# A change to a kernel

A Trainium2 kernel in Tile for eight cores. Each change is traced through the code before it is run; then its result is given, and at the end why.

## The inputs

From the reference program:

~~~python
kernel_name = 'mk_flamingo_gated_d1_seqx_r8_480754'
~~~

The reference program's inputs, by name, type and shape, before any split over the cores:

~~~text
x: bfloat16 [2, 256, 128]
ctx_1024: bfloat16 [2, 512, 128]
g_xattn: bfloat16 [1]
g_ffn: bfloat16 [1]
L0_xattn_Wq1: bfloat16 [128, 512]
L0_xattn_Wk1: bfloat16 [128, 512]
L0_xattn_Wv1: bfloat16 [128, 512]
L0_xattn_Wk2: bfloat16 [128, 512]
L0_xattn_Wv2: bfloat16 [128, 512]
L0_xattn_Wo: bfloat16 [512, 128]
L0_xattn_bo: bfloat16 [128]
L0_ffn_gate_w: bfloat16 [128, 8]
L0_ffn_gate_b: bfloat16 [8]
L0_ffn_w1: bfloat16 [8, 128, 512]
L0_ffn_b1: bfloat16 [8, 512]
L0_ffn_w2: bfloat16 [8, 512, 128]
L0_ffn_b2: bfloat16 [8, 128]
L0_ffn_ws1: bfloat16 [128, 512]
L0_ffn_bs1: bfloat16 [512]
L0_ffn_ws2: bfloat16 [512, 128]
L0_ffn_bs2: bfloat16 [128]
~~~

## The kernel

This version passes the check below.

~~~python
import concourse.bass as bass
import concourse.tile as tile
from concourse import mybir
from concourse.libnrt import ArmIdentity
from concourse.kernels.custom_comms.operand import DstId, get_peer_info, remote_transfer
F32 = mybir.dt.float32
BF16 = mybir.dt.bfloat16
ALU = mybir.AluOpType
ACTF = mybir.ActivationFunctionType
AX = mybir.AxisListType
NARM = 256
PA_OF = {}
for _k in range(NARM):
    _a = ArmIdentity(_k, n=NARM)
    PA_OF[_k // 128, _a.logical] = _a.pa
def half_mask(mask, t):
    bits = [k for k in range(16) if mask >> k & 1]
    return sum(1 << k for k in bits[t::2])
def input_shard_spec():
    return {"x": ("core_a", None, None), "ctx_1024": ("core_a", None, None)}
def kernel(tc, ins, outs):
    nc = tc.nc
    out = outs[0]
    x, ctx = ins["x"], ins["ctx_1024"]
    W = lambda n: ins["L0_xattn_" + n]
    Fw = lambda n: ins["L0_ffn_" + n]
    with tc.sbuf_pool(name="sb", bufs=1) as sb, tc.psum_pool(name="ps", bufs=1) as ps, tc.manual_schedule():
        cnt = [0]
        def T(shape, dt, name):
            cnt[0] += 1
            return sb.tile(shape, dt, name=f"{name}_{cnt[0]}")
        def P(k, shape, dt=F32):
            cnt[0] += 1
            return ps.tile(shape, dt, name=f"p{cnt[0]}", tag=f"b{k}")
        xk = T([128, 2, 128], BF16, "xk")
        cx = T([128, 4, 128], BF16, "cx")
        wq = T([128, 512], BF16, "wq")
        wk1 = T([128, 512], BF16, "wk1")
        wk2 = T([128, 512], BF16, "wk2")
        wv1 = T([128, 512], BF16, "wv1")
        wv2 = T([128, 512], BF16, "wv2")
        wo = T([128, 4, 128], BF16, "wo")
        xr = T([64, 128], BF16, "xr")
        gg = T([128, 2], BF16, "gg")
        bo = T([64, 128], BF16, "bo")
        gw = T([128, 8], BF16, "gw")
        gb = T([128, 8], BF16, "gb")
        b1 = T([128, 512], BF16, "b1")
        b2 = T([128, 128], BF16, "b2")
        w1 = T([128, 9, 512], BF16, "w1")
        w2 = T([128, 9, 4, 128], BF16, "w2")
        nc.sync.dma_start(out=xk[:], in_=x[0, :, :].rearrange("(p t) d -> p t d", t=2))
        nc.scalar.dma_start(out=wk1[:], in_=W("Wk1")[:, :])
        nc.sync.dma_start(out=wk2[:], in_=W("Wk2")[:, :])
        nc.scalar.dma_start(out=cx[:], in_=ctx[0, :, :].rearrange("(p t) d -> p t d", t=4))
        nc.sync.dma_start(out=wq[:], in_=W("Wq1")[:, :])
        nc.sync.dma_start(out=wv1[:], in_=W("Wv1")[:, :])
        nc.sync.dma_start(out=wv2[:], in_=W("Wv2")[:, :])
        nc.sync.dma_start(out=bo[:], in_=W("bo")[:].partition_broadcast(64))
        nc.sync.dma_start(out=wo[:], in_=W("Wo")[:, :].rearrange("(i p) d -> p i d", p=128))
        nc.sync.dma_start(out=w1[:, 0:8, :], in_=Fw("w1")[:, :, :].rearrange("e d h -> d e h"))
        nc.sync.dma_start(out=w1[:, 8, :], in_=Fw("ws1")[:, :])
        zz = T([128, 128], BF16, "zz")
        nc.gpsimd.memset(zz[:], 0.0)
        ident = T([128, 128], BF16, "ident")
        nc.gpsimd.memset(ident[:], 0.0)
        nc.gpsimd.affine_select(out=ident[:], in_=ident[:], compare_op=ALU.not_equal, fill=1.0,
                                base=0, pattern=[[-1, 128]], channel_multiplier=1)
        junk = T([128, 1], F32, "junk")
        nc.scalar.preload_act_table_set("natural_log_exp_and_others")
        qz = T([128, 4, 2, 64], BF16, "qz")
        for hh in range(2):
            nc.vector.memset(qz[64 * (1 - hh):64 * (2 - hh), :, hh, :], 0.0)
        eps = T([128, 1], F32, "eps")
        nc.vector.memset(eps[:], 1e-5)
        onec = T([128, 1], BF16, "onec")
        nc.vector.memset(onec[:], 1.0)
        wvz = T([128, 2, 2, 4, 2, 64], BF16, "wvz")
        xrbc = T([128, 128], F32, "xrbc")
        zT = T([128, 128], BF16, "zT")
        comb = T([128, 128], BF16, "comb")
        combT = T([128, 128], BF16, "combT")
        nc.vector.memset(xrbc[64:128, :], 0.0)
        nc.vector.memset(zT[:, 64:128], 0.0)
        nc.vector.memset(combT[:, 64:128], 0.0)
        nc.vector.memset(comb[:], 0.0)
        onef = T([128, 128], F32, "onef")
        nc.vector.memset(onef[:], 1.0)
        blk = T([128, 128], BF16, "blk")
        nc.vector.memset(blk[:], 0.0)
        nc.vector.memset(blk[0:64, 0:64], 1.0)
        nc.vector.memset(blk[64:128, 64:128], 1.0)
        O = T([128, 4, 128], BF16, "O")
        nc.vector.memset(O[:, :, 64:128], 0.0)
        id2 = T([128, 64], F32, "id2")
        id2t = T([128, 64], F32, "id2t")
        IND = T([128, 9, 64], BF16, "IND")
        nc.vector.tensor_copy(out=IND[:, 0, :], in_=ident[:, 8:9].to_broadcast([128, 64]))
        nc.vector.tensor_copy(out=IND[:, 1:9, :], in_=ident[:, 0:8].unsqueeze(2).to_broadcast([128, 8, 64]))
        nc.vector.tensor_tensor(out=id2[:], in0=ident[:, 0:64], in1=ident[:, 64:128], op=ALU.add)
        jv = nc.vector.partition_id() % 4
        nc.gpsimd.dma_start(out=gg[:, 0:1], in_=ins["g_xattn"][:].partition_broadcast(128))
        nc.gpsimd.dma_start(out=gg[:, 1:2], in_=ins["g_ffn"][:].partition_broadcast(128))
        pw = P(4, [128, 512])
        def warm(n, cols=512):
            for _ in range(n):
                nc.tensor.matmul(pw[:, 0:cols], lhsT=zz[:], rhs=zz[:, 0:1].to_broadcast([128, cols]), start=True, stop=True)
        def tpe(k, src, n):
            p = P(k, [128, n, 128], BF16)
            for i in range(n):
                nc.tensor.transpose(p[:, i, :], src(i), ident[:])
            return p
        warm(6)
        st = T([128, 2, 6], F32, "st")
        mv = T([128, 2, 2], F32, "mv")
        rs = T([128, 2], F32, "rs")
        lv = T([128, 2], F32, "lv")
        xn = T([128, 2, 128], BF16, "xn")
        for t in range(2):
            nc.vector.bn_stats(out=st[:, t, :], in_=xk[:, t, :])
        for t in range(2):
            nc.vector.bn_aggr(out=mv[:, t, :], in_=st[:, t, :])
        nc.scalar.activation(out=lv[:], in_=mv[:, :, 1], func=ACTF.Ln, bias=eps[:])
        nc.scalar.activation(out=rs[:], in_=lv[:], func=ACTF.Exp, scale=-0.5)
        for t in range(2):
            nc.vector.tensor_scalar(out=xn[:, t, :], in0=xk[:, t, :], scalar1=mv[:, t, 0:1], scalar2=rs[:, t:t + 1],
                                    op0=ALU.subtract, op1=ALU.mult)
        jg = nc.gpsimd.partition_id() % 4
        nc.gpsimd.dma_start(out=xr[:], in_=x[0, bass.ds(jg * 64, 64), :].rearrange("(u t) d -> t u d", t=2))
        nc.gpsimd.memset(gb[:], 0.0)
        nc.gpsimd.memset(b2[:], 0.0)
        nc.gpsimd.memset(b1[:], 0.0)
        for hh in range(2):
            for s in range(2):
                nc.gpsimd.memset(wvz[:, s, hh, :, 1 - hh, :], 0.0)
        nc.sync.dma_start(out=b1[0:8, :], in_=Fw("b1")[:, :])
        nc.sync.dma_start(out=b1[8:9, :], in_=Fw("bs1")[:].unsqueeze(0))
        nc.sync.dma_start(out=gw[:], in_=Fw("gate_w")[:, :])
        nc.sync.dma_start(out=gb[0:1, :], in_=Fw("gate_b")[:].unsqueeze(0))
        nc.sync.dma_start(out=w2[:, 8, :, :], in_=Fw("ws2")[:, :].rearrange("(p c) d -> p c d", c=4))
        nc.sync.dma_start(out=w2[:, 0:8, :, :], in_=Fw("w2")[:, :, :].rearrange("e (p c) d -> p e c d", c=4))
        nc.sync.dma_start(out=b2[0:8, :], in_=Fw("b2")[:, :])
        nc.sync.dma_start(out=b2[8:9, :], in_=Fw("bs2")[:].unsqueeze(0))
        for s, wv in enumerate((wv1, wv2)):
            for hh in range(2):
                nc.gpsimd.tensor_copy(out=wvz[:, s, hh, :, hh, :], in_=wv[:].rearrange("p (i h d) -> p i h d", i=4, h=2)[:, :, hh, :])
        cxT = T([128, 4, 128], BF16, "cxT")
        xnT = T([128, 2, 128], BF16, "xnT")
        Q = T([128, 2, 512], BF16, "Q")
        eg = T([128, 2], F32, "eg")
        tgf = T([128, 2], F32, "tgf")
        tg, tf = tgf[:, 0:1], tgf[:, 1:2]
        tfh = T([128, 1], F32, "tfh")
        xrb = T([64, 128], F32, "xrb")
        keysT = [xnT[:, 0, :], xnT[:, 1, :]] + [cxT[:, t, :] for t in range(4)]
        keysN = [xn[:, 0, :], xn[:, 1, :]] + [cx[:, t, :] for t in range(4)]
        GR = ((0, 2), (2, 1), (3, 1))
        pe = [T([128, 6, 128], BF16, f"pe{i}") for i in range(4)]
        X = [T([128, 2, 128], BF16, f"X{i}") for i in range(4)]
        rc = T([128, 4], F32, "rc")
        dg = T([128, 4, 64], BF16, "dg")
        rl = T([128, 4, 64], F32, "rl")
        pX, pO, pL, pB, pSs, pR = {}, {}, {}, {}, {}, {}
        dgm = T([128, 4, 128], BF16, "dgm")
        safe = [False]
        units = [(0, (0, 1)), (0, (2, 3, 4, 5)), (1, (0, 1)), (1, (2, 3, 4, 5)), (2, (0, 1)), (2, (2, 3, 4, 5)), (3, (0, 1, 2)), (3, (3, 4, 5))]
        GI = (0, 0, 1, 2)
        def smm(k):
            i, cs = units[k]
            pS = P((3, 0, 1, 4, 2, 3, 0, 1)[k], [128, len(cs), 128])
            for z, c in enumerate(cs):
                nc.tensor.matmul(pS[:, z, :], lhsT=keysT[c], rhs=Q[:, 0 if c < 2 else 1, i * 128:(i + 1) * 128],
                                 start=z == 0, stop=False if safe[0] else z == len(cs) - 1)
                if safe[0]:
                    nc.tensor.matmul(pS[:, z, :], lhsT=allo[:], rhs=dgm[:, i, :], start=False, stop=z == len(cs) - 1)
            nc.scalar.activation(out=pe[i][:, cs[0]:cs[-1] + 1, :], in_=pS[:], func=ACTF.Exp)
        xqT = T([128, 2, 32], BF16, "xqT")
        wkT = [T([128, 4, 128], BF16, f"wkT{s}") for s in range(2)]
        half = lambda hh: slice(64 * hh, 64 * hh + 64)
        p1 = tpe(0, lambda i: wk1[:, i * 128:(i + 1) * 128], 4)
        p2 = tpe(1, lambda i: wk2[:, i * 128:(i + 1) * 128], 4)
        p3a = tpe(2, lambda i: cx[:, i, :], 2)
        p4 = tpe(3, lambda i: xn[:, i, :], 2)
        nc.scalar.copy(out=wkT[0][:], in_=p1[:])
        nc.scalar.copy(out=wkT[1][:], in_=p2[:])
        nc.scalar.activation(out=eg[:], in_=gg[:], func=ACTF.Exp, scale=-2.0)
        nc.vector.tensor_copy(out=cxT[:, 0:2, :], in_=p3a[:])
        nc.vector.tensor_copy(out=xqT[:], in_=p4[:, :, bass.ds(jv * 32, 32)])
        nc.vector.tensor_copy(out=xnT[:], in_=p4[:])
        p3b = tpe(6, lambda i: cx[:, 2 + i, :], 2)
        nc.scalar.copy(out=cxT[:, 2:4, :], in_=p3b[:])
        nc.vector.tensor_scalar(out=eg[:], in0=eg[:], scalar1=1.0, scalar2=None, op0=ALU.add)
        IS = ((0,), (1,), (2, 3))
        def qmm(b):
            js = IS[b]
            pq = []
            for hh in range(2):
                p = P(((5, 0), (4, 1), (7, 2))[b][hh], [128, len(js), 64])
                for z, i in enumerate(js):
                    nc.tensor.matmul(p[:, z, :], lhsT=wq[:, i * 128:(i + 1) * 128], rhs=xqT[:].rearrange("p t u -> p (t u)"),
                                     start=True, stop=True)
                pq.append(p)
            isl = slice(js[0], js[-1] + 1)
            nc.scalar.activation(out=qz[half(1), isl, 1, :], in_=pq[1][half(1), :, :], func=ACTF.Copy, scale=0.125)
            return lambda: nc.vector.tensor_scalar(out=qz[half(0), isl, 0, :], in0=pq[0][half(0), :, :], scalar1=0.125, scalar2=None, op0=ALU.mult)
        qcopies = {}
        def q2mm(b):
            js = IS[b]
            for s in range(2):
                pQ = P(((5, 0), (4, 1), (2, 3))[b][s], [128, len(js), 2, 64])
                for z, i in enumerate(js):
                    nc.tensor.matmul(pQ[:, z, :, :], lhsT=wkT[s][:, i, :], rhs=qz[:, i, :, :], start=True, stop=True)
                qcopies[b, s] = lambda s=s, pQ=pQ: (nc.vector.tensor_copy if s == 0 or b == 2 else nc.scalar.copy)(
                    out=Q[:, s, 128 * js[0]:128 * js[-1] + 128], in_=pQ[:].rearrange("p i h n -> p (i h n)"))
                if b < 2:
                    qcopies[b, s]()
        qmm(0)()
        nc.vector.reciprocal(out=eg[:], in_=eg[:])
        qmm(1)()
        q3 = qmm(2)
        nc.vector.tensor_scalar(out=tgf[:], in0=eg[:], scalar1=2.0, scalar2=-1.0, op0=ALU.mult, op1=ALU.add)
        q2mm(0); q2mm(1)
        nc.vector.tensor_scalar(out=tfh[:], in0=tf, scalar1=0.5, scalar2=None, op0=ALU.mult)
        nc.vector.tensor_copy(out=comb[:, 8:9], in_=tf)
        q3()
        smm(0); smm(1); smm(2); smm(3)
        q2mm(2)
        qcopies[2, 0]()
        xrb0 = T([64, 128], F32, "xrb0")
        nc.gpsimd.tensor_scalar(out=xrb0[:], in0=bo[:], scalar1=tg[0:64, :], scalar2=None, op0=ALU.mult)
        nc.gpsimd.tensor_tensor(out=xrb[:], in0=xrb0[:], in1=xr[:], op=ALU.add)
        nc.gpsimd.tensor_scalar(out=id2t[:], in0=id2[:], scalar1=tg, scalar2=None, op0=ALU.mult)
        ws = [T([128, 4, 64 >> k], F32, f"ws{k}") for k in range(7)]
        for k in range(7):
            src = wo if k == 0 else ws[k - 1]
            nc.gpsimd.tensor_tensor(out=ws[k][:], in0=src[:, :, 0:64 >> k], in1=src[:, :, 64 >> k:128 >> k], op=ALU.add)
        wm = T([128, 4], BF16, "wm")
        nc.gpsimd.tensor_scalar(out=wm[:], in0=ws[6][:, :, 0], scalar1=-1.0 / 128, scalar2=None, op0=ALU.mult)
        allo = T([128, 128], BF16, "allo")
        nc.gpsimd.memset(allo[:], 1.0)
        iot = T([128, 8], F32, "iot")
        nc.gpsimd.iota(iot[:], pattern=[[1, 8]], base=0, channel_multiplier=0, allow_small_or_imprecise_dtypes=True)
        M = [T([128, 3, 64], BF16, f"M{u}") for u in range(6)]
        for u in range(6):
            nc.gpsimd.memset(M[u][:, (2 if 0 < u < 4 else 1):3, :], 0.0)
        every = T([32, 8, 2, 128], BF16, "every")
        nc.gpsimd.memset(every[:], 0.0)
        str_ = T([64, 6], F32, "str")
        mvr = T([64, 2], F32, "mvr")
        cl = T([128, 4], F32, "cl")
        def check():
            nc.vector.tensor_scalar(out=cl[:], in0=rc[:], scalar1=1e-15, scalar2=1e15, op0=ALU.max, op1=ALU.min)
            nc.vector.tensor_tensor(out=cl[:], in0=cl[:], in1=rc[:], op=ALU.is_equal)
        def checksum():
            p = P(1, [128, 4])
            nc.tensor.matmul(p[:], lhsT=onef[:], rhs=cl[:], start=True, stop=True)
            with nc.allow_low_precision(reason="integer counts up to 512 are exact"):
                nc.vector.tensor_reduce(out=flag[:], in_=p[0:1, :], axis=AX.X, op=ALU.add)
        def lmm(k):
            i, cs = units[k]
            g = GI[i]
            i0, n = GR[g]
            if i == i0 and cs[0] == 0:
                pL[g] = P((5, 5, 4)[g], [128, n])
            for c in cs:
                nc.tensor.matmul(pL[g][:, i - i0:i - i0 + 1], lhsT=pe[i][:, c, :], rhs=onec[:],
                                 start=c == 0 and i == i0, stop=c == 5 and i == i0 + n - 1)
        def xmm(k):
            i, cs = units[k]
            for c in cs:
                if c in (0, 2):
                    pX[i, c // 2] = P({(3, 2): 0, (2, 2): 2}.get((i, c), (7, 6)[c // 2]), [128, 128])
                nc.tensor.matmul(pX[i, 0 if c < 2 else 1][:], lhsT=keysN[c], rhs=pe[i][:, c, :],
                                 start=c in (0, 2), stop=c in (1, 5))
        def xcopy(i, s, eng):
            (nc.scalar.copy if eng == "a" else nc.vector.tensor_copy)(out=X[i][:, s, :], in_=pX[i, s][:])
        def recip(g):
            i0, n = GR[g]
            nc.vector.reciprocal(out=rc[:, i0:i0 + n], in_=pL[g][:])
        def diag(g):
            i0, n = GR[g]
            nc.vector.tensor_tensor(out=dg[:, i0:i0 + n, :], in0=id2t[:].unsqueeze(1).to_broadcast([128, n, 64]),
                                    in1=rc[:, i0:i0 + n].unsqueeze(2).to_broadcast([128, n, 64]), op=ALU.mult)
        def bmm(g):
            i0, n = GR[g]
            pB[g] = P((3, 5, 4)[g], [128, n, 64])
            nc.tensor.matmul(pB[g][:], lhsT=blk[:], rhs=dg[:, i0:i0 + n, :], start=True, stop=True)
        def rlcopy(g, eng):
            i0, n = GR[g]
            (nc.scalar.copy if eng == "a" else nc.vector.tensor_copy)(out=rl[:, i0:i0 + n, :], in_=pB[g][:])
        def omm(g):
            i0, n = GR[g]
            pO[g] = P((2, 6, 1)[g], [128, n, 64])
            for s in range(2):
                for ii in range(n):
                    for hh in range(2):
                        nc.tensor.matmul(pO[g][:, ii, :], lhsT=wvz[:, s, hh, i0 + ii, :, :].rearrange("p h d -> p (h d)"),
                                         rhs=X[i0 + ii][:, s, hh * 64:(hh + 1) * 64],
                                         start=s == 0 and ii == 0 and hh == 0, stop=s == 1 and ii == n - 1 and hh == 1)
        def onorm(g):
            i0, n = GR[g]
            nc.vector.tensor_tensor(out=O[:, i0:i0 + n, 0:64], in0=pO[g][:], in1=rl[:, i0:i0 + n, :], op=ALU.mult)
        def rtmm(g):
            i0, n = GR[g]
            if g == 0:
                pR[1] = P(5, [128, 64])
                nc.tensor.matmul(pR[1][:], lhsT=xrbc[:], rhs=id2[:], start=True, stop=False)
            for i in range(i0, i0 + n):
                nc.tensor.matmul(pR[1][:], lhsT=wm[:, i:i + 1].to_broadcast([128, 128]), rhs=O[:, i, 0:64], start=False, stop=False)
                nc.tensor.matmul(pR[1][:], lhsT=wo[:, i, :], rhs=O[:, i, 0:64], start=False, stop=i == 3)
        def rmm(g):
            i0, n = GR[g]
            if g == 0:
                pR[0] = P(7, [128, 128])
            for i in range(i0, i0 + n):
                nc.tensor.matmul(pR[0][:], lhsT=O[:, i, :], rhs=wo[:, i, :], start=i == 0, stop=i == 3)
        y = T([64, 128], BF16, "y")
        flag = T([1, 1], mybir.dt.int32, "flag")
        pwd = {}
        def warm(n, cols=512):
            for _ in range(n):
                nc.tensor.matmul(pwd[0][:, 0:cols], lhsT=zz[:], rhs=zz[:, 0:1].to_broadcast([128, cols]), start=True, stop=True)
        def run():
            if safe[0]:
                nc.scalar.preload_act_table_set("natural_log_exp_and_others")
            if safe[0]:
                smm(0); smm(1); smm(2); smm(3)
            lmm(0); xmm(0); xcopy(0, 0, "v")
            if not safe[0]:
                qcopies[2, 1]()
            smm(4)
            lmm(1); xmm(1); xcopy(0, 1, "v")
            smm(5); lmm(2); xmm(2); xcopy(1, 0, "v")
            if not safe[0]:
                nc.vector.bn_stats(out=str_[:], in_=xrb[:])
            smm(6); lmm(3); recip(0); xmm(3); xcopy(1, 1, "v"); diag(0)
            if not safe[0]:
                nc.vector.bn_aggr(out=mvr[:], in_=str_[:])
            smm(7); lmm(4); xmm(4); xcopy(2, 0, "v")
            lmm(5); recip(1); xmm(5); xcopy(2, 1, "a"); diag(1)
            bmm(0); rlcopy(0, "a")
            if not safe[0]:
                nc.vector.tensor_scalar(out=xrbc[0:64, :], in0=xrb[:], scalar1=mvr[:, 0:1], scalar2=None, op0=ALU.subtract)
            lmm(6); xmm(6); xcopy(3, 0, "a")
            lmm(7); recip(2); xmm(7); bmm(1); xcopy(3, 1, "a"); rlcopy(1, "a"); diag(2)
            omm(0); onorm(0)
            omm(1); onorm(1)
            bmm(2); rlcopy(2, "a"); omm(2)
            rtmm(0)
            onorm(2)
            if not safe[0]:
                check()
            rtmm(1)
            order = [(8,), (0, 1), (2, 3), (4, 5), (6, 7)]
            b1v = b1[:].rearrange("k (p c) -> k c p", c=4)
            pH = {}
            def bias(u):
                m = len(order[u])
                j = 0 if u == 0 else order[u][0] + 1
                pH[u] = P(u, [128, m, 4, 64])
                for c in range(4):
                    nc.tensor.matmul(pH[u][:, :, c, :], lhsT=b1v[:, c, :], rhs=IND[:, j:j + m, :], start=c == 0, stop=False)
            rtmm(2)
            bias(4)
            sq = T([128, 64], BF16, "sq")
            x2 = T([64, 128], F32, "x2")
            nc.scalar.activation(out=sq[:], in_=pR[1][:], func=ACTF.Square)
            pV = P(6, [128, 64])
            nc.tensor.matmul(pV[:], lhsT=allo[:], rhs=sq[:], start=True, stop=True)
            if not safe[0]:
                checksum()
            bias(3); bias(2); bias(0)
            bias(1)
            lv2 = T([128, 64], F32, "lv2")
            rs2 = T([128, 64], F32, "rs2")
            nc.scalar.activation(out=lv2[:], in_=pV[:], func=ACTF.Ln, bias=eps[:], scale=1.0 / 128)
            nc.scalar.activation(out=rs2[:], in_=lv2[:], func=ACTF.Exp, scale=-0.5)
            nc.scalar.preload_act_table_set("gelu_and_others")
            nc.vector.tensor_tensor(out=zT[:, 0:64], in0=pR[1][:], in1=rs2[:], op=ALU.mult)
            def f1(u):
                for k, e in enumerate(order[u]):
                    w1v = w1[:, e, :].rearrange("d (p c) -> d c p", c=4)
                    for c in range(4):
                        nc.tensor.matmul(pH[u][:, k, c, :], lhsT=w1v[:, c, :], rhs=zT[:, 0:64], start=False,
                                         stop=c == 3 and k == len(order[u]) - 1)
            hs = [T([128, len(es), 4, 64], BF16, f"h{u}") for u, es in enumerate(order)]
            def gelu(u, ks=slice(0, 2)):
                ks = slice(ks.start, min(ks.stop, len(order[u])))
                nc.scalar.activation(out=hs[u][:, ks, :, :], in_=pH[u][:, ks, :, :], func=ACTF.Gelu)
            pY = {}
            def f2(u, ks=(0, 1)):
                es = order[u]
                if u == 4:
                    p = pY[u, ks[0]] = P((5, 0)[ks[0]], [128, 1, 64])
                else:
                    p = pY[u] = P(u, [128, len(es), 64])
                ks = ks[:len(es)]
                for z, k in enumerate(ks):
                    for c in range(4):
                        nc.tensor.matmul(p[:, z, :], lhsT=w2[:, es[k], c, :], rhs=hs[u][:, k, c, :],
                                         start=z == 0 and c == 0, stop=c == 3 and z == len(ks) - 1)
            pG = P(6, [128, 8])
            nc.tensor.matmul(pG[:], lhsT=ident[:, 0:1].to_broadcast([128, 128]), rhs=gb[:], start=True, stop=False)
            nc.tensor.matmul(pG[:], lhsT=zT[:], rhs=gw[:], start=False, stop=True)
            f1(0)
            rmm(0); rmm(1); rmm(2)
            f1(1)
            m8 = T([128, 8], F32, "m8")
            nc.vector.max(out=m8[:], in_=pG[:])
            lg = T([128, 8], F32, "lg")
            nc.vector.tensor_copy(out=lg[:], in_=pG[:])
            nb = T([128, 1], F32, "nb")
            i8 = T([128, 8], mybir.dt.uint32, "i8")
            nc.vector.tensor_scalar(out=nb[:], in0=m8[:, 0:1], scalar1=m8[:, 1:2], scalar2=-0.5, op0=ALU.add, op1=ALU.mult)
            nc.vector.max_index(out=i8[:], in_max=m8[:], in_values=lg[:])
            th = T([128, 8], F32, "th")
            nc.scalar.activation(out=th[:], in_=lg[:], func=ACTF.Tanh, bias=nb[:])
            gelu(0); gelu(1)
            mk = T([128, 2, 8], F32, "mk")
            nc.vector.tensor_tensor(out=mk[:], in0=iot[:].unsqueeze(1).to_broadcast([128, 2, 8]),
                                    in1=i8[:, 0:2].unsqueeze(2).to_broadcast([128, 2, 8]), op=ALU.is_equal)
            sel = T([128, 8], F32, "sel")
            nc.vector.tensor_tensor(out=sel[:], in0=mk[:, 0, :], in1=mk[:, 1, :], op=ALU.add)
            nc.vector.tensor_scalar(out=sel[:], in0=sel[:], scalar1=tfh[:], scalar2=None, op0=ALU.mult)
            nc.vector.scalar_tensor_tensor(out=comb[:, 0:8], in0=th[:], scalar=1.0, in1=sel[:], op0=ALU.add, op1=ALU.mult)
            f1(2); gelu(2)
            nc.vector.tensor_tensor(out=x2[:], in0=pR[0][0:64, :], in1=xrb[:], op=ALU.add)
            f1(3); f1(4)
            f2(0)
            nc.vector.tensor_scalar(out=M[0][:, 0, :], in0=pY[0][:, 0, :], scalar1=tf, scalar2=None, op0=ALU.mult)
            Cb = T([128, 8, 64], F32, "Cb")
            pC = []
            for b in range(2):
                p = P((5, 7)[b], [128, 4, 64])
                for k in range(4):
                    nc.tensor.matmul(p[:, k, :], lhsT=comb[:, 4 * b + k:4 * b + k + 1].to_broadcast([128, 128]), rhs=ident[:, 0:64],
                                     start=k == 0, stop=k == 3)
                pC.append(p)
                nc.vector.tensor_copy(out=Cb[:, 4 * b:4 * b + 4, :], in_=p[:])
            pCT = P(6, [128, 64])
            nc.tensor.matmul(pCT[:], lhsT=comb[:], rhs=ident[:, 0:64], start=True, stop=True)
            gelu(3); gelu(4, slice(0, 1)); gelu(4, slice(1, 2))
            nc.scalar.copy(out=combT[:, 0:64], in_=pCT[:])
            def mm(u, ks=slice(0, 2)):
                e = order[u][ks.start]
                n = ks.stop - ks.start
                src = pY[u][:, ks, :] if u < 4 else pY[u, ks.start][:]
                dst = M[u][:, ks, :] if u < 4 else M[u + ks.start][:, 0:1, :]
                nc.vector.tensor_tensor(out=dst, in0=src, in1=Cb[:, e:e + n, :], op=ALU.mult)
            def zmm(u, k):
                nc.tensor.matmul(pZ[:], lhsT=(M[u][:, k:k + 2, :] if u < 4 else M[u + k][:, 0:2, :]).rearrange("p a b -> p (a b)"), rhs=ident[:], start=u == 0,
                                 stop=u == 4 and k == 1)
            f2(1); mm(1)
            f2(2); mm(2)
            f2(3)
            mm(3)
            pZ = P(7, [128, 128])
            f2(4, (0,)); mm(4, slice(0, 1))
            zmm(0, 0); zmm(1, 0)
            f2(4, (1,))
            zmm(1, 1)
            zmm(2, 0); zmm(2, 1)
            zmm(3, 0); zmm(3, 1)
            nc.tensor.matmul(pZ[:], lhsT=combT[:], rhs=b2[:], start=False, stop=False)
            zmm(4, 0)
            mm(4, slice(1, 2))
            zmm(4, 1)
            nc.vector.tensor_tensor(out=y[:], in0=pZ[0:64, :], in1=x2[:], op=ALU.add)
        run()
        ok = nc.values_load(flag[0:1, 0:1], engines=[mybir.EngineType.PE, mybir.EngineType.Activation, mybir.EngineType.DVE],
                            min_val=0, max_val=1024)
        with tc.If(ok < 512):
            safe[0] = True
            for i in range(4):
                mx = T([128, 3], F32, "mx")
                for s, keys in enumerate((xnT, cxT)):
                    p = P(s, [128, 256 * (1 + s)])
                    nc.tensor.matmul(p[:], lhsT=Q[:, s, i * 128:(i + 1) * 128], rhs=keys[:].rearrange("p a b -> p (a b)"), start=True, stop=True)
                    nc.vector.reduce_max(out=mx[:, s:s + 1], in_=p[:], axis=AX.X)
                nc.vector.tensor_scalar(out=mx[:, 2:3], in0=mx[:, 0:1], scalar1=mx[:, 1:2], scalar2=-1.0, op0=ALU.max, op1=ALU.mult)
                nc.vector.tensor_scalar(out=dgm[:, i, :], in0=ident[:], scalar1=mx[:, 2:3], scalar2=None, op0=ALU.mult)
            run()
        with tc.collective(replica_groups=[list(range(8))], shared_outs=[every[:]], sems=1) as cc:
            (recv,) = cc.sems
            for arm in tc.SwitchCoreId([mybir.EngineType.Pool], n=NARM):
                r = arm.logical % 8
                base = arm.logical - r
                dst = PA_OF[arm.node_id_4, base]
                info = get_peer_info(arm.pa, dst)
                cc.remote_dma_fused([
                    remote_transfer(dst_ids=[DstId(rid=info.peer_routing_id, pnc=info.peer_pid)],
                                    dma_engine_mask=half_mask(info.peer_dma_mask, t), remote_sem=recv.sem,
                                    src=y[32 * t:32 * t + 32, :], dst=every[:, r, t, :])
                    for t in range(2)])
                if r == 0:
                    total = sum(bin(get_peer_info(PA_OF[arm.node_id_4, base + k], dst).peer_dma_mask).count("1") for k in range(8))
                    cc.wait_inc(recv, total, acquire=[every[:]])
        nc.sync.dma_start(out=out[:, :, :].rearrange("b s d -> (b s) d").rearrange("(r u t) f -> u r (t f)", r=8, t=2), in_=every[:].rearrange("u r t f -> u r (t f)"))
~~~

## The check

Each version is built for the chip and then run in the instruction-level simulator with its race detector on. The run must end, and the outputs must be finite and agree with the reference within bounds. A version can fail by a data race, a semaphore race, a deadlock, NaN or inf, wrong values, a read of memory that it has not written, or a refusal by the build. The simulator fills memory that was never written with NaN and refuses most reads of bytes that still belong to an earlier tile. Tile gives a tile its slot at its first write; tiles of one tag take their slots in the order in which the code first writes them, while other ready work may be reordered; a deadlock over slots is found when the kernel is built. The race detector takes semaphore waits and drains, with what follows from them, as order. Queue order serves between TensorE's matmuls and transposes, except in the row-tile case below; on another engine it does not order a compute instruction's write after an earlier compute instruction's read, whatever the distance. It also counts as data races, when nothing orders them, two engines on one PSUM bank and 32-partition quadrant, reads included; two matmuls from different row tiles of one tiling mode into one bank and quadrant; and two Pool instructions in which different Q7 cores both read or both write the same 16 partitions, the cores being counted from each operand's start partition. A wait on an engine's compute instruction covers its earlier compute instructions. Most reads of SBUF or PSUM bytes last written under another tensor's name are refused, padding included.

## Change 1, to the kernel above

~~~diff
--- before.py
+++ after.py
@@ -84,8 +84,6 @@
         nc.vector.memset(zT[:, 64:128], 0.0)
         nc.vector.memset(combT[:, 64:128], 0.0)
         nc.vector.memset(comb[:], 0.0)
-        onef = T([128, 128], F32, "onef")
-        nc.vector.memset(onef[:], 1.0)
         blk = T([128, 128], BF16, "blk")
         nc.vector.memset(blk[:], 0.0)
         nc.vector.memset(blk[0:64, 0:64], 1.0)
@@ -248,12 +246,13 @@
         str_ = T([64, 6], F32, "str")
         mvr = T([64, 2], F32, "mvr")
         cl = T([128, 4], F32, "cl")
+        clb = T([128, 4], BF16, "clb")
         def check():
             nc.vector.tensor_scalar(out=cl[:], in0=rc[:], scalar1=1e-15, scalar2=1e15, op0=ALU.max, op1=ALU.min)
-            nc.vector.tensor_tensor(out=cl[:], in0=cl[:], in1=rc[:], op=ALU.is_equal)
+            nc.vector.tensor_tensor(out=clb[:], in0=cl[:], in1=rc[:], op=ALU.is_equal)
         def checksum():
-            p = P(1, [128, 4])
-            nc.tensor.matmul(p[:], lhsT=onef[:], rhs=cl[:], start=True, stop=True)
+            p = P(0, [128, 4])
+            nc.tensor.matmul(p[:], lhsT=allo[:], rhs=clb[:], start=True, stop=True)
             with nc.allow_low_precision(reason="integer counts up to 512 are exact"):
                 nc.vector.tensor_reduce(out=flag[:], in_=p[0:1, :], axis=AX.X, op=ALU.add)
         def lmm(k):
@@ -303,7 +302,7 @@
         def rtmm(g):
             i0, n = GR[g]
             if g == 0:
-                pR[1] = P(5, [128, 64])
+                pR[1] = P(3, [128, 64])
                 nc.tensor.matmul(pR[1][:], lhsT=xrbc[:], rhs=id2[:], start=True, stop=False)
             for i in range(i0, i0 + n):
                 nc.tensor.matmul(pR[1][:], lhsT=wm[:, i:i + 1].to_broadcast([128, 128]), rhs=O[:, i, 0:64], start=False, stop=False)
@@ -320,7 +319,24 @@
         def warm(n, cols=512):
             for _ in range(n):
                 nc.tensor.matmul(pwd[0][:, 0:cols], lhsT=zz[:], rhs=zz[:, 0:1].to_broadcast([128, cols]), start=True, stop=True)
-        def run():
+        order = [(8,), (0, 1), (2, 3), (4, 5), (6, 7)]
+        UB = (0, 1, 2, 5, 4)
+        b1v = b1[:].rearrange("k (p c) -> k c p", c=4)
+        pH = {}
+        sq = T([128, 64], BF16, "sq")
+        lv2 = T([128, 64], F32, "lv2")
+        rs2 = T([128, 64], F32, "rs2")
+        m8 = T([128, 8], F32, "m8")
+        lg = T([128, 8], F32, "lg")
+        nb = T([128, 1], F32, "nb")
+        def bias(u):
+            m = len(order[u])
+            j = 0 if u == 0 else order[u][0] + 1
+            pH[u] = P(UB[u], [128, m, 4, 64])
+            for c in range(4):
+                nc.tensor.matmul(pH[u][:, :, c, :], lhsT=b1v[:, c, :], rhs=IND[:, j:j + m, :], start=c == 0, stop=False)
+        okr = []
+        def attend():
             if safe[0]:
                 nc.scalar.preload_act_table_set("natural_log_exp_and_others")
             if safe[0]:
@@ -343,40 +359,38 @@
                 nc.vector.tensor_scalar(out=xrbc[0:64, :], in0=xrb[:], scalar1=mvr[:, 0:1], scalar2=None, op0=ALU.subtract)
             lmm(6); xmm(6); xcopy(3, 0, "a")
             lmm(7); recip(2); xmm(7); bmm(1); xcopy(3, 1, "a"); rlcopy(1, "a"); diag(2)
+            if not safe[0]:
+                check()
             omm(0); onorm(0)
             omm(1); onorm(1)
             bmm(2); rlcopy(2, "a"); omm(2)
             rtmm(0)
             onorm(2)
             if not safe[0]:
-                check()
+                checksum()
             rtmm(1)
-            order = [(8,), (0, 1), (2, 3), (4, 5), (6, 7)]
-            b1v = b1[:].rearrange("k (p c) -> k c p", c=4)
-            pH = {}
-            def bias(u):
-                m = len(order[u])
-                j = 0 if u == 0 else order[u][0] + 1
-                pH[u] = P(u, [128, m, 4, 64])
-                for c in range(4):
-                    nc.tensor.matmul(pH[u][:, :, c, :], lhsT=b1v[:, c, :], rhs=IND[:, j:j + m, :], start=c == 0, stop=False)
             rtmm(2)
             bias(4)
-            sq = T([128, 64], BF16, "sq")
-            x2 = T([64, 128], F32, "x2")
             nc.scalar.activation(out=sq[:], in_=pR[1][:], func=ACTF.Square)
             pV = P(6, [128, 64])
             nc.tensor.matmul(pV[:], lhsT=allo[:], rhs=sq[:], start=True, stop=True)
             if not safe[0]:
-                checksum()
+                okr.append(nc.values_load(flag[0:1, 0:1], engines=[mybir.EngineType.PE, mybir.EngineType.Activation, mybir.EngineType.DVE],
+                                          min_val=0, max_val=1024))
             bias(3); bias(2); bias(0)
             bias(1)
-            lv2 = T([128, 64], F32, "lv2")
-            rs2 = T([128, 64], F32, "rs2")
             nc.scalar.activation(out=lv2[:], in_=pV[:], func=ACTF.Ln, bias=eps[:], scale=1.0 / 128)
             nc.scalar.activation(out=rs2[:], in_=lv2[:], func=ACTF.Exp, scale=-0.5)
             nc.scalar.preload_act_table_set("gelu_and_others")
             nc.vector.tensor_tensor(out=zT[:, 0:64], in0=pR[1][:], in1=rs2[:], op=ALU.mult)
+            pG = P(6, [128, 8])
+            nc.tensor.matmul(pG[:], lhsT=ident[:, 0:1].to_broadcast([128, 128]), rhs=gb[:], start=True, stop=False)
+            nc.tensor.matmul(pG[:], lhsT=zT[:], rhs=gw[:], start=False, stop=True)
+            nc.vector.max(out=m8[:], in_=pG[:])
+            nc.vector.tensor_copy(out=lg[:], in_=pG[:])
+            nc.vector.tensor_scalar(out=nb[:], in0=m8[:, 0:1], scalar1=m8[:, 1:2], scalar2=-0.5, op0=ALU.add, op1=ALU.mult)
+        def ffn():
+            x2 = T([64, 128], F32, "x2")
             def f1(u):
                 for k, e in enumerate(order[u]):
                     w1v = w1[:, e, :].rearrange("d (p c) -> d c p", c=4)
@@ -391,27 +405,18 @@
             def f2(u, ks=(0, 1)):
                 es = order[u]
                 if u == 4:
-                    p = pY[u, ks[0]] = P((5, 0)[ks[0]], [128, 1, 64])
+                    p = pY[u, ks[0]] = P((3, 0)[ks[0]], [128, 1, 64])
                 else:
-                    p = pY[u] = P(u, [128, len(es), 64])
+                    p = pY[u] = P(UB[u], [128, len(es), 64])
                 ks = ks[:len(es)]
                 for z, k in enumerate(ks):
                     for c in range(4):
                         nc.tensor.matmul(p[:, z, :], lhsT=w2[:, es[k], c, :], rhs=hs[u][:, k, c, :],
                                          start=z == 0 and c == 0, stop=c == 3 and z == len(ks) - 1)
-            pG = P(6, [128, 8])
-            nc.tensor.matmul(pG[:], lhsT=ident[:, 0:1].to_broadcast([128, 128]), rhs=gb[:], start=True, stop=False)
-            nc.tensor.matmul(pG[:], lhsT=zT[:], rhs=gw[:], start=False, stop=True)
             f1(0)
             rmm(0); rmm(1); rmm(2)
             f1(1)
-            m8 = T([128, 8], F32, "m8")
-            nc.vector.max(out=m8[:], in_=pG[:])
-            lg = T([128, 8], F32, "lg")
-            nc.vector.tensor_copy(out=lg[:], in_=pG[:])
-            nb = T([128, 1], F32, "nb")
             i8 = T([128, 8], mybir.dt.uint32, "i8")
-            nc.vector.tensor_scalar(out=nb[:], in0=m8[:, 0:1], scalar1=m8[:, 1:2], scalar2=-0.5, op0=ALU.add, op1=ALU.mult)
             nc.vector.max_index(out=i8[:], in_max=m8[:], in_values=lg[:])
             th = T([128, 8], F32, "th")
             nc.scalar.activation(out=th[:], in_=lg[:], func=ACTF.Tanh, bias=nb[:])
@@ -431,7 +436,7 @@
             Cb = T([128, 8, 64], F32, "Cb")
             pC = []
             for b in range(2):
-                p = P((5, 7)[b], [128, 4, 64])
+                p = P((3, 7)[b], [128, 4, 64])
                 for k in range(4):
                     nc.tensor.matmul(p[:, k, :], lhsT=comb[:, 4 * b + k:4 * b + k + 1].to_broadcast([128, 128]), rhs=ident[:, 0:64],
                                      start=k == 0, stop=k == 3)
@@ -466,10 +471,8 @@
             mm(4, slice(1, 2))
             zmm(4, 1)
             nc.vector.tensor_tensor(out=y[:], in0=pZ[0:64, :], in1=x2[:], op=ALU.add)
-        run()
-        ok = nc.values_load(flag[0:1, 0:1], engines=[mybir.EngineType.PE, mybir.EngineType.Activation, mybir.EngineType.DVE],
-                            min_val=0, max_val=1024)
-        with tc.If(ok < 512):
+        attend()
+        with tc.If(okr[0] < 512):
             safe[0] = True
             for i in range(4):
                 mx = T([128, 3], F32, "mx")
@@ -479,7 +482,8 @@
                     nc.vector.reduce_max(out=mx[:, s:s + 1], in_=p[:], axis=AX.X)
                 nc.vector.tensor_scalar(out=mx[:, 2:3], in0=mx[:, 0:1], scalar1=mx[:, 1:2], scalar2=-1.0, op0=ALU.max, op1=ALU.mult)
                 nc.vector.tensor_scalar(out=dgm[:, i, :], in0=ident[:], scalar1=mx[:, 2:3], scalar2=None, op0=ALU.mult)
-            run()
+            attend()
+        ffn()
         with tc.collective(replica_groups=[list(range(8))], shared_outs=[every[:]], sems=1) as cc:
             (recv,) = cc.sems
             for arm in tc.SwitchCoreId([mybir.EngineType.Pool], n=NARM):
~~~

### Trace

1. The hunks, in order.
 - `onef` and its memset go (SBUF, 512 bytes per partition).
 - `clb` [128,4] BF16 is added. `check()` writes it, and `checksum()` moves from bank b1 to b0 with `lhsT=allo`, `rhs=clb`.
 - `pR[1]` moves from b5 to b3.
 - `order`, `b1v`, `pH`, `bias`, `sq`, `lv2`, `rs2`, `m8`, `lg`, `nb` move out of `run`. `UB = (0, 1, 2, 5, 4)` gives the banks of `pH`.
 - `run` splits into `attend()` and `ffn()`. `check()` moves ahead of `omm(0)`, `checksum()` ahead of `rtmm(1)`, and `values_load` into `attend`.
 - `pG` (b6) and its readers `max`, `tensor_copy`, `nb` move into `attend`.
 - `pY[4,0]` and `pC[0]` move from b5 to b3; `pY[u]` uses `UB[u]`.
 - The `If` now holds only `attend()`; `ffn()` follows it once.

2. `onef` removed: is another use left? Its only reader was `lhsT=onef[:]` in `checksum`, now `allo`. `nc.gpsimd.memset(allo[:], 1.0)` is traced before `attend()`, with all 128x128 elements written. Both operands are BF16 in SBUF. Each output is a count up to 128, accumulated in FP32, so four columns sum to at most 512 exactly. The reduce into `flag` is unchanged and keeps its low-precision guard. Closed.

3. `check()` earlier: is `rc` complete? `recip(0)` writes columns 0:2, `recip(1)` column 2, `recip(2)` column 3. `recip(2)` stands in the line just above `check()`. `cl` is written in full, then `clb` in full, before the matmul. Tile tracks the vector read-after-write, so the same-engine hazard the Trainium skill describes gets its wait. Closed.

4. Slots in the first `attend()`, each bank's previous tile against the new first write.
 - b0: `smm(6)`, then `pX[3,1]` from `xmm(6)` with c=2, read by `xcopy(3, 1, "a")`, then `checksum`, read by `tensor_reduce`, then `bias(0)`. Every reader precedes the next writer.
 - b1: `smm(7)`, `pO[2]`, read by `onorm(2)`, then `bias(1)`.
 - b2: `pX[2,1]`, read by `xcopy(2, 1, "a")`, `pO[0]`, read by `onorm(0)`, then `bias(2)`.
 - b3: `smm(5)`, `pB[0]`, read by `rlcopy(0, "a")`, then `pR[1]`.
 - b4: `pL[2]`, read by `recip(2)`, `pB[2]`, read by `rlcopy(2, "a")`, then `bias(4)`.
 - b5: `pL[0]`, `pL[1]`, `pB[1]`, read by `rlcopy(1, "a")`, then `bias(3)`.
 - b6: `pX`, `pO[1]`, `pV`, read by `Ln`, then `pG`.
 - b7: `pX[3,0]`, read by `xcopy(3, 0, "a")`.
 No circular wait arises.

5. Slots in `ffn()`. `pR[0]` takes b7 after `pX[3,0]`. `pY[0]` on b0 follows `gelu(0)`. `pC[0]` on b3 follows the read of `pR[1]` by the `zT` multiply; `pC[1]` on b7 follows the `x2` add. `pCT` on b6 follows the `lg` copy. `f2(1)`, `f2(2)`, `f2(3)` take b1, b2, b5 after their gelus. `pY[4,0]` on b3 follows the first `Cb` copy; `pY[4,1]` on b0 follows the `M[0]` read. `pZ` on b7 follows the second `Cb` copy. Closed: no deadlock by slots.

6. `values_load` earlier: can its wait circle? `flag` needs `tensor_reduce`, which needs the checksum matmul, which needs `clb`. On the vector queue `onorm(2)` sits ahead of the reduce and needs only `omm(2)` and `rlcopy(2, "a")`, traced earlier. The loads on PE, Activation and DVE come after the reduce. `okr` is appended once, since the inner call has `safe[0]` true. Closed.

7. Do zeroed written-bits hurt `pH`? The Trainium skill's PSUM page says a `first_mm` clears the whole bank in its quadrants. `bias` starts at c=0 and the later c overwrite clear columns. Between `bias(u)` and `f1(u)` no start matmul targets b0, b1, b2, b5 or b4 on the straight path: only `pG` on b6 and `pR[0]` on b7 start. Physically the bias sums stand with their bits set.

8. SBUF values crossing the `If`: `zT`, `m8`, `lg`, `nb`, `O`, `xrb` are single tiles allocated outside both calls. Whichever `attend()` ran last wrote them under the same name. The activation set is `gelu_and_others` at the end of either path. Closed.

9. PSUM values crossing the `If`: which tile does `pH[u]` name in `ffn()`? `bias` runs `pH[u] = P(UB[u], [128, m, 4, 64])` on every call, and `P` increments `cnt[0]` and makes a new tile. The Python body under `with tc.If(okr[0] < 512):` is traced whatever the runtime value, so the second `attend()` replaces all five entries. After it, `pH[0]` names the inner tile, with first writes only inside the block.

10. Run the usual path, `flag` = 512. The condition is false, so only the outer `bias` matmuls execute, under the outer names. Then `f1(0)` issues `nc.tensor.matmul(pH[u][:, k, c, :], ..., start=False, ...)` on the inner tile: u=0, k=0, c=0, columns 0:64 of b0. The bytes were last written under the outer tile's name. Middle trip u=2 on b2 and last trip u=4 on b4 are the same.

11. Does the matching bank save it? Both tiles share tag b0 with bufs=1, hence one address, so the silicon would add to the outer bias. But `start=False` with bits set adds to the bytes already there, so their old content is consumed. The check refuses most reads of bytes last written under another tensor's name. `gelu` alone would be fine, since `f1` covers every column under the inner name. The accumulation is the exposed access. Should the simulator not treat the accumulation as a read, the sum is right and the run can pass.

12. If the condition were true, the inner `bias` would write the inner tiles and `f1` would match. The outer tiles have only the outer bias as accessors, so the slots of b0, b1 and b4 are free for the `mx` products and `smm`. No fault there. On the usual path all the `f1` writes and the earlier bias are TensorE, in queue order, so no race is added.

13. Weighing: the bank moves, the BF16 checksum and the earlier flag load close. The remaining fault is `pH` being rebound inside a skipped branch, so that `f1(0)` accumulates onto bytes belonging to the outer tile. It is met first at `f1(0)` if accumulation counts as a read. The forecast is a refused read of another tile's data, with a pass as the alternative.

Verdict before the run: it reads memory that it has not written, or goes out of bounds (chance of passing: 36 in 100).

### Result

The version read memory that it had not written, or went out of bounds.

~~~text
concourse.bass_interp.WorkerFailure: Worker process crashed during simulation: 1 (exit code 1), 2 (exit code 1), 3 (exit code 1), 4 (exit code 1), 5 (exit code 1), 6 (exit code 1), 7 (exit code 1), 8 (exit code 1)
Worker 1 raised RuntimeError: Attempt to read data for psum tensor p185_802 (id: 91) accessed memory that's potentially conflicting with
- p140_548 (line 34, id: 50)
(The other workers' errors are in this exception's `raised`, and on stderr.)
~~~

## Trying a fix

Steps 9 to 11 found it. By the code's count `p185` is the inner `pH[0]`, read by the accumulation of `f1(0)`; `p140`, id 50, is the outer `pH[0]`. `bias` has to run after the block, in `ffn()`, because the inner `attend()` reuses those banks.

~~~diff
--- before.py
+++ after.py
@@ -371,5 +371,4 @@
             rtmm(1)
             rtmm(2)
-            bias(4)
             nc.scalar.activation(out=sq[:], in_=pR[1][:], func=ACTF.Square)
             pV = P(6, [128, 64])
@@ -378,6 +377,4 @@
                 okr.append(nc.values_load(flag[0:1, 0:1], engines=[mybir.EngineType.PE, mybir.EngineType.Activation, mybir.EngineType.DVE],
                                           min_val=0, max_val=1024))
-            bias(3); bias(2); bias(0)
-            bias(1)
             nc.scalar.activation(out=lv2[:], in_=pV[:], func=ACTF.Ln, bias=eps[:], scale=1.0 / 128)
             nc.scalar.activation(out=rs2[:], in_=lv2[:], func=ACTF.Exp, scale=-0.5)
@@ -392,4 +389,6 @@
         def ffn():
             x2 = T([64, 128], F32, "x2")
+            bias(4); bias(3); bias(2); bias(0)
+            bias(1)
             def f1(u):
                 for k, e in enumerate(order[u]):
~~~

All five `pH` tiles are now created, started and accumulated once, after the block, so no PSUM tile crosses it. Their banks b0, b1, b2, b5 and b4 have had their last readers in either `attend()`, and `pY` follows the gelus. The values that still cross are SBUF tiles made once. The remaining risk is the rest of `ffn()`, which the first fault kept from running; its bank order shows no cycle. Chance of passing: 88 in 100.

The patched version passed the check.

The pass confirms that issuing every `bias` after the block cures the naming fault, and the rest of `ffn()` passes too; the patched version was not run on a chip. It does not show that the branch was taken. The patch gives up the place of the bias matmuls inside `attend()`, beside `Square`, `Ln` and `Exp`; the split stays. By the code, each `bias(u)` could also stand directly before its `f1(u)` (not run).

## Why change 1 failed

The deciding rule is the check's: most reads of bytes last written under another name are refused, and an accumulating matmul reads. Before the change `bias` and `f1` stood in one `run()` call, so each accumulation used the tile that the same call had started.

Only the checker objects. Tag b0 has one slot, nothing starts on that bank in between, and the PSUM page says that aliasing tensors share the written-bits, so the add would land on the right sums (not run).

The trace in hindsight. Steps 9 to 11 decided it. The result settles step 11's doubt, since the accumulation does count as a read, and removes step 13's alternative of a pass.

Step 7 is false in "only `pG` on b6 and `pR[0]` on b7 start". `pV` also starts on b6 after `bias(4)`, and each later `bias` starts its own bank, b5 for `bias(3)`. No bank is started again between its `bias` and its `f1`, so the conclusion on the sums stands.

Step 8 is false for `xrb`: no `attend()` writes it, since `nc.gpsimd.tensor_tensor(out=xrb[:], ...)` writes it once before the first call; its conclusion stands. Step 1 is loose in two places: the `If` also keeps the `mx` loop ahead of `attend()`, and the instruction that writes `nb` reads `m8`, not `pG`.

The pass of the patched version showed no second fault behind the first.

To carry over. When a tail is moved out of a conditional that re-traces its producer, check every Python name the tail uses: a tile rebound inside the branch is unwritten when the branch is skipped, and most reads of it are then refused, the one that a `start=False` matmul makes where it accumulates included.
